# A change to a kernel

A Trainium2 kernel in raw Bass. Each change is traced through the code before it is run; then its result is given, and at the end why.

## The inputs

From the reference program:

~~~python
kernel_name = 'mk_lm_tower_d1_tok_ids256_r4_a9478b'
~~~

The reference program's inputs, by name, type and shape:

~~~text
x: int32 [128, 128]
L0_tok_emb_table: float32 [25001, 64]
L0_tok_geo_table: float32 [25001, 64]
L0_tok_visit_table: float32 [25001, 24]
L0_tok_w_item: float32 [64, 64]
L0_tok_b_item: float32 [64]
L0_tok_w_geo: float32 [64, 64]
L0_tok_b_geo: float32 [64]
L0_tok_w_visit: float32 [24, 64]
L0_tok_b_visit: float32 [64]
L0_tok_w_fuse: float32 [192, 64]
L0_tok_b_fuse: float32 [64]
L0_tok_ln_gamma: float32 [64]
L0_tok_ln_beta: float32 [64]
L0_attn_Wq: float32 [64, 64]
L0_attn_bq: float32 [64]
L0_attn_Wk: float32 [64, 64]
L0_attn_bk: float32 [64]
L0_attn_Wv: float32 [64, 64]
L0_attn_bv: float32 [64]
L0_attn_Wo: float32 [64, 64]
L0_attn_bo: float32 [64]
L0_ffn_attention_mask: float32 [8, 1, 1, 1024]
L0_ffn_wr: float32 [64, 1]
L0_ffn_br: float32 [1]
L0_ffn_w1: float32 [64, 256]
L0_ffn_b1: float32 [256]
L0_ffn_w2: float32 [256, 64]
L0_ffn_b2: float32 [64]
~~~

## The kernel

This version passes the check below. Parts that the changes do not touch are left out, as marked.

~~~python
from contextlib import ExitStack
import concourse.bass as bass
from concourse import mybir
F32 = mybir.dt.float32
F32R = mybir.dt.float32r
BF16 = mybir.dt.bfloat16
I32 = mybir.dt.int32
ALU = mybir.AluOpType
ACT = mybir.ActivationFunctionType
AX = mybir.AxisListType.X
P = 128
D = 64
VD = 24
FEAT = 2 * D + VD
HEADS = 4
HD = D // HEADS
HID = 4 * D
GB = 4
NG = P // GB
GT = GB * P
KEEP = P // 2 - 1
LN_EPS = 1e-5
SCALE = HD ** -0.5
LOWEST = -3.0e38
FIRST = 4
TAIL = P - GB * 4
PARTS = ((0, TAIL), (TAIL, P))
DVE_SUMS = ((0, 16), (16, 8), (24, 16), (40, 8), (48, 8), (56, 8), (TAIL, 8), (P - GB, GB))
POOL_SUMS = ((64, 8), (72, 8), (80, 8), (88, 8), (96, 8), (104, 8), (TAIL + 8, 4))
ACT_SCALES = (2, 5)
STORES = "DPDDPDDPPPDPDPD"
SPLIT_ROUNDS = 4
_COLS = [
# ... lines 34 to 43 left out
PACKED = _at
SPLIT = COL["w_1"][1]
def build(nc, ids, table, packed, out):
    with ExitStack() as ctx:
        def sb(name, shape, dt=F32):
            return ctx.enter_context(nc.sbuf_tensor(name, shape, dt))
        def sem(name):
            return ctx.enter_context(nc.semaphore(name))
# ... lines 52 to 69 left out
        R = sb("R", [P, P, D])
        Y = sb("Y", [P, P, D])
        W = sb("W", [P, P])
        idx = [sb(f"idx{p}", [P, GB], I32) for p in range(2)]
        G = [sb(f"G{p}", [P, GB, FEAT]) for p in range(2)]
# ... lines 75 to 97 left out
        V = [sb(f"V{p}", [P, GB, HEADS, HD + 1]) for p in range(2)]
# ... lines 99 to 119 left out
        bank = [ctx.enter_context(nc.psum_tensor(f"bank{n}", [P, 512], F32)) for n in range(8)]
# ... lines 121 to 126 left out
        gathered = [sem(f"gathered{p}") for p in range(2)]
        k_pair_in = [sem(f"k_pair_in{p}") for p in range(2)]
        q_bd_in = [sem(f"q_bd_in{p}") for p in range(2)]
        S = {n: sem(n) for n in (
            "idx_ready", "gv_ready", "gt_ready", "vt_ready", "gt_out", "vt_out", "ig_ready", "vi_ready",
            "cat_ready", "catv_ready", "fu_ready", "fused_ready", "ft_ready",
            "st1_ready", "mv1_ready", "rs1_ready", "rm1_ready", "t1_ready",
            "u0_ready", "u_ready", "h1_ready", "st2_ready", "mv2_ready", "rs2_ready", "x2_ready",
            "x2h_ready", "x2s_ready", "xt_ready", "x2t_ready", "q_ready", "k_ready", "v_ready",
            "qm_ready", "qs_ready", "kh_ready", "kl_ready", "v_lo_ready", "v_out", "k_bd_in",
            "s_ready", "max_ready", "mt_ready", "max_t_ready", "max_row_in", "st_ready",
            "prob_ready", "pv_ready", "rsum_ready", "o_ready", "ot_ready", "o_t_ready", "wo_ready",
            "h2_ready", "st3_ready", "mv3_ready", "rs3_ready", "x3_ready", "x3h_ready",
            "x3s_ready", "xw_ready", "w_ready", "r_ready", "x3t_ready", "x3t_out", "f1_ready",
            "hid_ready", "f2_ready", "y_ready",
        )}
        wT_ready, topk_step, coefT_ready, cT_ready, coef_ready = (
            sem(n) for n in ("wT_ready", "topk_step", "coefT_ready", "cT_ready", "coef_ready"))
        scaled, summed, pool_scaled, pool_summed = (
            sem(n) for n in ("scaled", "summed", "pool_scaled", "pool_summed"))
        act_scaled = sem("act_scaled")
        stored = sem("stored")
        passed = sem("passed")
        def wait(eng, name, per, g, k=None, alone=False):
            k = per if k is None else k
            if type(g) is int:
                if g < 0:
                    return
                if g >= NG:
                    g, k = NG - 1, per
            eng.wait_ge(S[name], g * per + k)
            if alone and type(g) is not int:
                eng.sem_inc(passed, 1)
        def on(g):
            return type(g) is not int or 0 <= g < NG
        def of(tile, g):
            return tile[:, bass.ds(g * GB, GB)]
        def pipeline(eng, step, ahead=2):
            turns = (NG - ahead - FIRST) // 2
            for i in range(-2, FIRST):
                step(i, i % 2, i // 2)
            with eng.Fori(0, turns) as t:
                for odd in range(2):
                    step(t * 2 + (FIRST + odd), odd, t + FIRST // 2)
            for i in range(FIRST + 2 * turns, NG + 2):
                step(i, i % 2, i // 2)
        def late(i):
            return type(i) is int and i >= NG
        def ffn_bank(d, n):
            return bank[2 - n] if late(d + 1) else bank[7 - n]
        def wo_bank(e):
            return bank[3] if late(e + 1) else bank[6]
        block = ctx.enter_context(nc.Block())
        @block.sync
        def _(sp):
            sp.dma_start(ids_sb[:, :], ids).then_inc(ids_in, 16)
            sp.dma_start(wt[:, :], packed).then_inc(consts_in, 16)
            sp.wait_ge(zeros_ready, 4)
            sp.wait_ge(bd_zeros_ready, 1)
            def step(i, odd, half):
                b, c = i + 1, i
                if on(c):
                    wait(sp, "max_t_ready", 1, c)
                    wait(sp, "st_ready", GB, c - 1)
                    sp.dma_start(max_row[0:1, :, :].rearrange("p b (h q) -> p (b h) q", h=HEADS
                                                              ).bitcast(F32),
                                 max_t[:, :].bitcast(F32)).then_inc(S["max_row_in"], 16)
                if on(b):
                    wait(sp, "kh_ready", 1, b)
                    wait(sp, "s_ready", GB, b - 1)
                    for h in range(HEADS):
                        rows = slice(32 * h, 32 * h + 32)
# ... lines 199 to 203 left out
                    for pair in range(2):
                        rows = slice(64 * pair, 64 * pair + 64)
                        sp.dma_start(k_pair[1 - odd][0:64, pair, :].bitcast(F32),
                                     k_hi[1 - odd][rows, :].bitcast(F32)
                                     ).then_inc(k_pair_in[1 - odd], 16)
                    wait(sp, "qs_ready", 1, b)
                    for h in range(HEADS):
                        rows = slice(32 * h, 32 * h + 32)
# ... lines 212 to 224 left out
            def store(first, count):
                sp.dma_start(out[first:first + count, :, :].rearrange("b t d -> t b d"),
                             R[:, first:first + count, :]).then_inc(stored, 16)
# ... lines 228 to 239 left out
        def _(pool):
            def fetch(g, par):
                pool.tensor_copy(idx[par][:, :], of(idx_all, g)).then_inc(S["idx_ready"], 1)
                wait(pool, "idx_ready", 1, g, alone=True)
                wait(pool, "gt_ready", 1, g - 2, alone=True)
                wait(pool, "gv_ready", 1, g - 2, alone=True)
                wait(pool, "u_ready", 1, g - 2, alone=True)
                for b in range(GB):
                    pool.indirect_dma_start(
                        G[par][:, b, :], None, table,
                        bass.IndirectOffsetOnAxis(ap=idx[par][:, b:b + 1], axis=0),
                    ).then_inc(gathered[par], 16)
            def rstd(mv, rs, src, dst, g):
                wait(pool, src, 1, g, alone=True)
                pool.tensor_scalar(rs[:, :], mv[:, :, 1], LN_EPS, None, ALU.add
                                   ).then_inc(S[dst], 1)
                wait(pool, dst, 2, g, 1, alone=True)
                pool.tensor_tensor(rs[:, :], rs[:, :], minus_half[:, :], ALU.pow
                                   ).then_inc(S[dst], 1)
            def visit(g, par, g_half):
                pool.wait_ge(gathered[par], g_half * 64 + 64)
                wait(pool, "vt_ready", 1, g - 1, alone=True)
                pool.tensor_copy(gv[:, :, :], G[par][:, :, 2 * D:FEAT]).then_inc(S["gv_ready"], 1)
            pool.wait_ge(ids_ready, 2)
# ... lines 264 to 275 left out
            def add_routed(n):
                first, count = POOL_SUMS[n]
                part = slice(first, first + count)
                pool.tensor_tensor(Y[:, part, :], Y[:, part, :],
                                   coef[:, part].unsqueeze(2).to_broadcast([P, count, D]),
                                   ALU.mult).then_inc(pool_scaled, 1)
                pool.wait_ge(pool_scaled, n + 1)
                pool.tensor_tensor(R[:, part, :], R[:, part, :], Y[:, part, :], ALU.add
                                   ).then_inc(pool_summed, 1)
            def step(i, odd, half):
# ... lines 286 to 290 left out
                if on(d):
                    wait(pool, "x3_ready", 1, d, alone=True)
                    wait(pool, "w_ready", 1, d - 1, alone=True)
                    pool.tensor_tensor(xw[:, :, :], x3[:, :, :],
                                       w["wr"].unsqueeze(1).to_broadcast([P, GB, D]), ALU.mult
                                       ).then_inc(S["xw_ready"], 1)
                    pool.tensor_tensor(of(R, d), of(R, d), x3[:, :, :], ALU.add
                                       ).then_inc(S["r_ready"], 1)
                if on(a):
                    wait(pool, "h1_ready", 1, a - 1, alone=True)
                    pool.tensor_tensor(
                        u0[:, :, :], of(valid, a).unsqueeze(2).to_broadcast([P, GB, D]),
                        b_tenth[:, :].unsqueeze(1).to_broadcast([P, GB, D]), ALU.mult
                    ).then_inc(S["u0_ready"], 1)
                    wait(pool, "u0_ready", 1, a, alone=True)
                    pool.tensor_tensor(u[:, :, :], u0[:, :, :], G[odd][:, :, 0:D], ALU.add
                                       ).then_inc(S["u_ready"], 1)
                if on(nxt):
                    visit(nxt, 1 - odd, half + 1 + odd)
                if on(a):
                    rstd(mv1, rs1, "mv1_ready", "rs1_ready", a)
                    wait(pool, "rs1_ready", 2, a, alone=True)
                    pool.tensor_tensor(rs1[:, :], rs1[:, :], of(valid, a), ALU.mult
                                       ).then_inc(S["rm1_ready"], 1)
                if on(a):
                    rstd(mv2, rs2, "mv2_ready", "rs2_ready", a)
                if type(i) is int and i >= NG - 1:
                    pool.wait_ge(coef_ready, 1)
                    wait(pool, "y_ready", 1, TAIL // GB - 1)
                    for n in {NG - 1: (0,), NG: (1,), NG + 1: (2, 3, 4, 5)}[i]:
                        add_routed(n)
            pipeline(pool, step, ahead=3)
            pool.wait_ge(coef_ready, 2)
            wait(pool, "y_ready", 1, NG - 2)
            add_routed(len(POOL_SUMS) - 1)
        @block.scalar
        def _(act):
            def scale_routed(n):
                act.wait_ge(coef_ready, 1)
                wait(act, "y_ready", 1, TAIL // GB - 1)
                first, count = DVE_SUMS[n]
                for q in range(first, first + count):
                    last = act.activation(Y[:, q, :], Y[:, q, :], ACT.Copy, scale=coef[:, q:q + 1])
                last.then_inc(act_scaled, 1)
            act.wait_ge(consts_ready, 1)
            act.wait_ge(zeros_ready, 3)
            def attention_out(e):
                wait(act, "ot_ready", 1, e)
                wait(act, "wo_ready", 1, e - 1)
                act.activation(o_t[:, :], bank[5][:, 0:GT // 2].bitcast(BF16), ACT.Copy
                               ).then_inc(S["o_t_ready"], 1)
            def step(i, odd, half):
                a, b, c, e, d = i + 2, i + 1, i, i - 1, i - 2
                if on(a):
                    wait(act, "gt_ready", 1, a)
                    act.activation(ig_in[:, :], bank[4][:, :], ACT.Copy).then_inc(S["gt_out"], 1)
                    wait(act, "vt_ready", 1, a)
                    act.activation(vi_in[0:GB * VD, :], bank[5][0:GB * VD, 0:P], ACT.Copy
                                   ).then_inc(S["vt_out"], 1)
                    wait(act, "ig_ready", 1, a)
                    act.activation(cat[:, :], bank[6][:, :], ACT.Gelu, bias=w["b_ig"]
                                   ).then_inc(S["cat_ready"], 1)
                    wait(act, "vi_ready", 1, a)
                    act.activation(catv[:, :], bank[7][:, 0:2 * P], ACT.Gelu, bias=w["b_vi"]
                                   ).then_inc(S["catv_ready"], 1)
                if on(a):
                    wait(act, "fu_ready", 1, a)
                    wait(act, "ft_ready", 1, a - 1)
                    act.activation(fused[:, :], bank[6][:, 0:2 * P], ACT.Gelu, bias=w["b_fu"]
                                   ).then_inc(S["fused_ready"], 1)
                if on(b):
                    wait(act, "xt_ready", 1, b)
                    wait(act, "v_ready", 1, b - 1)
                    act.activation(x2t[:, :], bank[4][:, :], ACT.Copy).then_inc(S["x2t_ready"], 1)
# ... lines 365 to 369 left out
                if on(b):
                    wait(act, "q_ready", 1, b)
                    wait(act, "qs_ready", 1, b - 1)
                    act.activation(q_mask[:, :].bitcast(F32R), bank[4][:, :], ACT.Identity,
                                   bias=bq_lo[:, :], scale=w["lo_row"]).then_inc(S["qm_ready"], 1)
                if late(i):
                    scale_routed(ACT_SCALES[i - NG])
                if on(d):
                    wait(act, "x3t_ready", 1, d)
                    act.activation(x3t[:, :], ffn_bank(d, 0)[:, :], ACT.Copy
                                   ).then_inc(S["x3t_out"], 1)
# ... lines 381 to 389 left out
                if on(d):
                    wait(act, "f2_ready", 1, d - 1)
                    for m in range(2):
                        wait(act, "f1_ready", 2, d, m + 1)
                        act.activation(hid[:, m, :], ffn_bank(d, m)[:, :], ACT.Gelu_apprx_tanh,
                                       bias=w["b_1"][:, m:m + 1]).then_inc(S["hid_ready"], 1)
                for s in range(GB):
                    if on(c):
                        wait(act, "pv_ready", 1, c - 1)
                        wait(act, "st_ready", GB, c, s + 1)
                        act.activation(prob[:, s, :, :].rearrange("p h q -> p (h q)"),
                                       bank[s][:, :], ACT.Exp, scale=SCALE
                                       ).then_inc(S["prob_ready"], 1)
                    if s == 0 and on(e) and not late(i):
                        attention_out(e)
            pipeline(act, step)
        @block.vector
        def _(dve):
            dve.wait_ge(ids_in, 16)
            dve.tensor_scalar(idx_all[:, :], ids_sb[:, :], 0, 25000, ALU.max, ALU.min
                              ).then_inc(ids_ready, 1)
            dve.tensor_scalar(valid[:, :], ids_sb[:, :], 0, None, ALU.not_equal
                              ).then_inc(ids_ready, 1)
            dve.memset(ones_r[:, :].bitcast(F32), 1.0)
# ... lines 414 to 417 left out
            dve.tensor_copy(ident_bf[:, :], ident)
            dve.tensor_scalar(g_tenth[:, :], w["gamma"], 0.1, None, ALU.mult)
            dve.tensor_scalar(b_tenth[:, :], w["beta"], 0.1, None, ALU.mult)
            dve.tensor_tensor(bq_lo[:, :], w["b_q"], w["lo_row"], ALU.mult).then_inc(topk_step, 1)
            dve.wait_ge(topk_step, 1)
# ... lines 423 to 441 left out
            def stats(src, st, done, g):
                for b in range(GB):
                    last = dve.bn_stats(st[:, b, :], src(b))
                last.then_inc(S[done], 1)
            def moments(st, mv, st_done, mv_done, g):
                wait(dve, st_done, 1, g, alone=True)
                for b in range(GB):
                    last = dve.bn_aggr(mv[:, b, :], st[:, b, :])
                last.then_inc(S[mv_done], 1)
            def normalize(dst, src, mv, rs, done, g):
                for b in range(GB):
                    last = dve.tensor_scalar(dst[:, b, :], src(b), mv[:, b, 0:1], rs[:, b:b + 1],
                                             ALU.subtract, ALU.mult)
                last.then_inc(S[done], 1)
            def split_hi(dst, src, done):
                dve.tensor_copy(dst[:, :, 0, :], src[:, :, :]).then_inc(S[done], 1)
            def split_lo(dst, src, hi_done, done, g):
                wait(dve, hi_done, 1, g)
                dve.tensor_tensor(dst[:, :, 1, :], src[:, :, :], dst[:, :, 0, :].bitcast(F32),
                                  ALU.subtract).then_inc(S[done], 1)
            def kept(g):
                return lambda s: R[:, bass.ds(g * GB + s, 1), :].rearrange("p b d -> p (b d)")
            ft = bank[5][:, 0:GB * D].rearrange("p (b d) -> p b d", b=GB)
            n = [setup_steps]
            def done(ins):
                n[0] += 1
                ins.then_inc(topk_step, 1)
                dve.wait_ge(topk_step, n[0])
            def take_weights(part):
                rows = slice(0, PARTS[part][1] - PARTS[part][0])
                dve.wait_ge(wT_ready, part + 1)
                done(dve.tensor_scalar(wt_rank[rows, :], bank[4 * (1 - part)][rows, 0:P],
                                       w["br"][rows, :], None, ALU.add))
            def rounds(part, r0, r1):
                rows = slice(0, PARTS[part][1] - PARTS[part][0])
                for r in range(r0, r1):
                    src = left if r else wt_rank
                    done(dve.max(top[rows, :], src[rows, :]))
                    done(dve.match_replace(left[rows, :], top[rows, :], src[rows, :], LOWEST))
            def select(part):
                rows = slice(0, PARTS[part][1] - PARTS[part][0])
                done(dve.max(top[rows, :], left[rows, :]))
                least = top[rows, KEEP % 8 - 1:KEEP % 8]
                dve.tensor_scalar(over[rows, :], wt_rank[rows, :], least, None, ALU.is_gt)
                done(dve.tensor_scalar(equal[rows, :], wt_rank[rows, :], least, None,
                                       ALU.is_equal))
                dve.tensor_reduce(room[rows, :], over[rows, :], AX, ALU.add, negate=True)
                done(dve.tensor_tensor_scan(order[rows, :], ones_r[rows, :].bitcast(F32),
                                            equal[rows, :], 0.0, ALU.mult, ALU.add))
                done(dve.tensor_scalar(room[rows, :], room[rows, :], float(KEEP), None, ALU.add))
                done(dve.scalar_tensor_tensor(order[rows, :], order[rows, :], room[rows, :],
                                              equal[rows, :], ALU.is_le, ALU.mult))
# ... lines 494 to 496 left out
            def take_coef(part):
                dve.wait_ge(cT_ready, part + 1)
                first, end = PARTS[part]
                dve.tensor_copy(coef[:, first:end], bank[4][:, 0:end - first]
                                ).then_inc(coef_ready, 1)
                dve.wait_ge(coef_ready, part + 1)
            def add_routed(n):
                first, count = DVE_SUMS[n]
                part = slice(first, first + count)
                if n in ACT_SCALES:
                    dve.wait_ge(act_scaled, ACT_SCALES.index(n) + 1)
                else:
                    dve.tensor_tensor(Y[:, part, :], Y[:, part, :],
                                      coef[:, part].unsqueeze(2).to_broadcast([P, count, D]),
                                      ALU.mult).then_inc(scaled, 1)
                    dve.wait_ge(scaled, n + 1 - sum(m < n for m in ACT_SCALES))
                dve.tensor_tensor(R[:, part, :], R[:, part, :], Y[:, part, :], ALU.add
                                  ).then_inc(summed, 1)
            def ffn_out(d):
                wait(dve, "f2_ready", 1, d)
                dve.tensor_tensor(
                    of(Y, d), ffn_bank(d, 0)[:, 0:GB * D].rearrange("p (b d) -> p b d", b=GB),
                    w["b2"].unsqueeze(1).to_broadcast([P, GB, D]), ALU.add
                ).then_inc(S["y_ready"], 1)
            def maxima(c, seqs):
                for s in seqs:
                    wait(dve, "s_ready", GB, c, s + 1)
                    dve.tensor_reduce(neg_max[:, HEADS * s:HEADS * s + HEADS],
                                      bank[s][:, :].rearrange("p (h k) -> p h k", h=HEADS),
                                      AX, ALU.max, negate=True).then_inc(S["max_ready"], 1)
            def step(i, odd, half):
                a, b, c, e, d = i + 2, i + 1, i, i - 1, i - 2
                if on(d):
                    wait(dve, "wo_ready", 1, d)
                    dve.tensor_tensor(of(R, d), of(R, d),
                                      wo_bank(d)[:, 0:GB * D].rearrange("p (b d) -> p b d", b=GB),
                                      ALU.add).then_inc(S["h2_ready"], 1)
                if on(b):
                    moments(st2, mv2, "st2_ready", "mv2_ready", b)
                if on(d):
                    wait(dve, "h2_ready", 1, d, alone=True)
                    stats(kept(d), st3, "st3_ready", d)
                if on(c):
                    maxima(c, (0,))
                if on(d):
                    moments(st3, mv3, "st3_ready", "mv3_ready", d)
                if on(c):
                    maxima(c, (1,))
                if type(i) is int and i == NG - 2:
                    take_weights(0)
                if on(b):
                    wait(dve, "rs2_ready", 2, b)
                    normalize(x2, kept(b), mv2, rs2, "x2_ready", b)
                    wait(dve, "x2_ready", 1, b)
                    wait(dve, "xt_ready", 1, b - 1)
                    split_hi(x2s, x2, "x2h_ready")
                    split_lo(x2s, x2, "x2h_ready", "x2s_ready", b)
                if on(c):
                    maxima(c, (2, 3))
                if late(i):
                    add_routed(1 if i == NG else 4)
                if on(d):
                    wait(dve, "rs3_ready", 2, d)
                    wait(dve, "r_ready", 1, d - 1)
                    normalize(x3, kept(d), mv3, rs3, "x3_ready", d)
                    wait(dve, "x3_ready", 1, d)
                    wait(dve, "x3t_ready", 1, d - 1)
                    split_hi(x3s, x3, "x3h_ready")
                    split_lo(x3s, x3, "x3h_ready", "x3s_ready", d)
                if on(e):
                    pv = bank[5][:, 0:GB * HEADS * (HD + 1)].rearrange(
                        "p (b h d) -> p b h d", b=GB, h=HEADS)
                    wait(dve, "pv_ready", 1, e)
                    dve.reciprocal(rsum[:, :, :], pv[:, :, :, HD]).then_inc(S["rsum_ready"], 1)
                    wait(dve, "rsum_ready", 1, e)
                    wait(dve, "ot_ready", 1, e - 1)
                    dve.tensor_tensor(
                        o[:, :, 0:D].rearrange("p b (h d) -> p b h d", h=HEADS), pv[:, :, :, 0:HD],
                        rsum[:, :, :].unsqueeze(3).to_broadcast([P, GB, HEADS, HD]), ALU.mult
                    ).then_inc(S["o_ready"], 1)
                if on(b):
                    wait(dve, "qm_ready", 1, b)
                    if on(c):
                        dve.wait_ge(q_bd_in[odd], half * 128 + 128)
                    wait(dve, "s_ready", GB, b - 1)
                    dve.scalar_tensor_tensor(q_s[:, :], bank[4][:, :], w["b_q"], q_mask[:, :],
                                             ALU.add, ALU.subtract).then_inc(S["qs_ready"], 1)
                if on(a):
                    wait(dve, "ft_ready", 1, a, alone=True)
                    stats(lambda s: ft[:, s, :], st1, "st1_ready", a)
                if on(b):
                    wait(dve, "kh_ready", 1, b)
                    if on(b - 2):
                        dve.wait_ge(k_pair_in[1 - odd], (half + odd) * 64)
                    dve.scalar_tensor_tensor(k_lo[1 - odd][:, :], bank[3][:, :], w["b_k"],
                                             k_hi[1 - odd][:, :].bitcast(F32),
                                             ALU.add, ALU.subtract).then_inc(S["kl_ready"], 1)
                if on(a):
                    moments(st1, mv1, "st1_ready", "mv1_ready", a)
                    wait(dve, "mv1_ready", 1, a)
                    for s in range(GB):
                        last = dve.scalar_tensor_tensor(t1[:, s, :], ft[:, s, :], mv1[:, s, 0:1],
                                                        g_tenth[:, :], ALU.subtract, ALU.mult)
                    last.then_inc(S["t1_ready"], 1)
                if on(b):
                    wait(dve, "v_ready", 1, b)
                    wait(dve, "pv_ready", 1, b - 2)
                    v_new = V[1 - odd][:, :, :, 0:HD]
                    v_ps = bank[4][:, :].rearrange("p (b k h d) -> p b k h d", b=GB, k=2, h=HEADS)
                    dve.tensor_tensor(
                        v_new, v_ps[:, :, 1],
                        w["bv"].rearrange("p (h d) -> p h d", h=HEADS).unsqueeze(1).to_broadcast(
                            [P, GB, HEADS, HD]), ALU.add).then_inc(S["v_lo_ready"], 1)
                if on(d):
                    wait(dve, "xw_ready", 1, d)
                    dve.tensor_reduce(of(W, d), xw[:, :, :], AX, ALU.add
                                      ).then_inc(S["w_ready"], 1)
                if on(b):
                    wait(dve, "v_lo_ready", 1, b)
                    dve.tensor_tensor(v_new, v_new, v_ps[:, :, 0], ALU.add
                                      ).then_inc(S["v_out"], 1)
                if on(a):
                    wait(dve, "t1_ready", 1, a)
                    wait(dve, "u_ready", 1, a)
                    wait(dve, "rm1_ready", 1, a)
                    for s in range(GB):
                        last = dve.scalar_tensor_tensor(kept(a)(s), t1[:, s, :], rs1[:, s:s + 1],
                                                        u[:, s, :], ALU.mult, ALU.add)
                    last.then_inc(S["h1_ready"], 1)
                if on(a):
                    wait(dve, "h1_ready", 1, a, alone=True)
                    stats(kept(a), st2, "st2_ready", a)
                if type(i) is int and i == NG - 2:
                    rounds(0, 0, SPLIT_ROUNDS)
                if type(i) is int and i == NG - 1:
                    rounds(0, SPLIT_ROUNDS, KEEP // 8)
                    select(0)
                if type(i) is int and i == NG - 1:
                    take_coef(0)
                    wait(dve, "r_ready", 1, TAIL // GB - 1)
                    add_routed(0)
                if on(d) and not late(i):
                    ffn_out(d)
                if type(i) is int and i == NG:
                    add_routed(2)
                    add_routed(3)
            pipeline(dve, step)
            take_weights(1)
            rounds(1, 0, KEEP // 8)
            select(1)
            ffn_out(NG - 2)
            add_routed(5)
            take_coef(1)
            wait(dve, "r_ready", 1, NG - 1)
            add_routed(6)
            ffn_out(NG - 1)
            wait(dve, "y_ready", 1, NG - 1)
            add_routed(7)
        @block.tensor
        def _(pe):
            pe.wait_ge(consts_ready, 1)
            pe.wait_ge(zeros_ready, 3)
            mm = nc.tensor.matmul
            def attention_t(e):
                wait(pe, "o_ready", 1, e)
                wait(pe, "t1_ready", 1, e + 3)
                for s in range(GB):
                    last = mm(bank[5][:, s * P // 2:(s + 1) * P // 2].bitcast(BF16),
                              o[:, s, :], ident_bf[:, :], start=True, stop=True,
                              is_transpose=True)
                last.then_inc(S["ot_ready"], 1)
            def project(e):
                wait(pe, "o_t_ready", 1, e)
                if late(e + 1):
                    wait(pe, "prob_ready", GB, e)
                else:
                    wait(pe, "hid_ready", 2, e - 1)
                for s in range(GB):
                    for n in range(3):
                        last = mm(wo_bank(e)[:, s * D:(s + 1) * D],
                                  o_t[0:D + 1, s * P:(s + 1) * P], wo_part[0:D + 1, n, :],
                                  start=(n == 0), stop=(n == 2))
                last.then_inc(S["wo_ready"], 1)
            def ffn_second(d):
                wait(pe, "hid_ready", 2, d)
                for s in range(GB):
                    for m in range(2):
                        last = mm(ffn_bank(d, 0)[:, s * D:(s + 1) * D],
                                  hid[:, m, s * P:(s + 1) * P], w["w_2"][:, m * D:(m + 1) * D], start=(m == 0), stop=(m == 1))
                last.then_inc(S["f2_ready"], 1)
            def weights_t(part):
                first, end = PARTS[part]
                wait(pe, "w_ready", 1, end // GB - 1)
                wait(pe, "v_out", 1, NG - 2 + part)
                mm(bank[4 * (1 - part)][0:end - first, 0:P], W[:, first:end], ident,
                   start=True, stop=True, is_transpose=True).then_inc(wT_ready, 1)
            def coefficients(part):
                rows = slice(0, PARTS[part][1] - PARTS[part][0])
                pe.wait_ge(coefT_ready, part + 1)
                mm(bank[4][:, rows], coef_t[rows, :], ident[rows, rows],
                   start=True, stop=True, is_transpose=True).then_inc(cT_ready, 1)
            def values(e, odd, seqs):
                for s in seqs:
                    for h in range(HEADS):
                        at = (s * HEADS + h) * (HD + 1)
                        last = mm(bank[5][:, at:at + HD + 1], prob[:, s, h, :],
                                  V[1 - odd][:, s, h, :], start=True, stop=True)
                return last
            def scores_t(c, odd, seqs):
                for s in seqs:
                    tok = slice(s * P, (s + 1) * P)
                    mm(bank[s][:, :], ones_r[:, :], max_row[:, s, :], start=True, stop=False)
                    for pair in range(2):
                        last = mm(bank[s][:, pair * 2 * P:(pair + 1) * 2 * P],
                                  k_pair[odd][:, pair, tok],
                                  q_bd[odd][:, s, pair, :, :].rearrange("p h q -> p (h q)"),
                                  start=False, stop=(pair == 1))
                    last.then_inc(S["st_ready"], 1)
            def step(i, odd, half):
                a, b, c, e, d = i + 2, i + 1, i, i - 1, i - 2
                if type(i) is int and i == NG - 2:
                    weights_t(0)
                if type(i) is int and i == NG + 1:
                    weights_t(1)
                if on(a):
                    pe.wait_ge(gathered[odd], (half + 1) * 64 + 64)
                    wait(pe, "v_out", 1, a - 2)
                    for s in range(GB):
                        last = mm(bank[4][:, s * P:(s + 1) * P], G[odd][:, s, 0:2 * D], ident,
                                  start=True, stop=True, is_transpose=True)
                    last.then_inc(S["gt_ready"], 1)
                if on(a):
                    wait(pe, "gv_ready", 1, a)
                    wait(pe, "t1_ready", 1, a - 1)
                    wait(pe, "o_t_ready", 1, a - 4)
                    mm(bank[5][0:GB * VD, 0:P], gv[:, :, :].rearrange("p b d -> p (b d)"), ident,
                       start=True, stop=True, is_transpose=True).then_inc(S["vt_ready"], 1)
                if on(c):
                    wait(pe, "k_bd_in", 64, c)
                    wait(pe, "qs_ready", 1, c)
                    for s in range(GB):
                        wait(pe, "prob_ready", GB, c - 1, s + 1)
                        mm(bank[s][:, :], q_s[:, s * P:(s + 1) * P],
                           k_bd[:, s, :, :].rearrange("p h k -> p (h k)"), start=True, stop=True
                           ).then_inc(S["s_ready"], 1)
                if on(a):
                    wait(pe, "gt_out", 1, a)
                    wait(pe, "h2_ready", 1, a - 4)
                    mm(bank[6][:, :], w["w_ig"], ig_in[:, :], start=True, stop=True
                       ).then_inc(S["ig_ready"], 1)
                if on(e):
                    wait(pe, "prob_ready", GB, e)
                    wait(pe, "v_out", 1, e)
                    wait(pe, "vt_out", 1, e + 3)
                    values(e, odd, (0,))
                if on(a):
                    wait(pe, "vt_out", 1, a)
                    wait(pe, "y_ready", 1, a - 5)
                    for n in range(2):
                        last = mm(bank[7][:, n * P:(n + 1) * P],
                                  w["w_vi"][0:GB * VD, n * P:(n + 1) * P], vi_in[0:GB * VD, :],
                                  start=True, stop=True)
                    last.then_inc(S["vi_ready"], 1)
                if on(e):
                    values(e, odd, (1,))
                if on(a):
                    wait(pe, "catv_ready", 1, a)
                    mm(bank[6][:, 0:2 * P], w["w_fv"], catv[:, :], start=True, stop=False)
                    for n, wf in enumerate(("w_fe", "w_fo")):
                        last = mm(bank[6][:, 0:2 * P], w[wf],
                                  cat[:, :].rearrange("p (r s q) -> p s r q", r=2, s=2)[:, n],
                                  start=False, stop=(n == 1))
                    last.then_inc(S["fu_ready"], 1)
                if on(b):
                    wait(pe, "x2s_ready", 1, b)
                    wait(pe, "gt_out", 1, b + 1)
                    for s in range(GB):
                        last = mm(bank[4][:, s * P:(s + 1) * P],
                                  x2s[:, s, :, :].rearrange("p k d -> p (k d)").bitcast(F32),
                                  ident, start=True, stop=True, is_transpose=True)
                    last.then_inc(S["xt_ready"], 1)
                if on(e):
                    values(e, odd, (2,))
                if on(c):
                    wait(pe, "max_ready", GB, c)
                    mm(bank[0][:, 0:P], neg_max[:, :], ident, start=True, stop=True,
                       is_transpose=True).then_inc(S["mt_ready"], 1)
                if on(b):
                    wait(pe, "x2t_ready", 1, b)
                    mm(bank[4][:, :], hi["w_q"], x2t[:, :], start=True, stop=False)
                    mm(bank[4][:, :], lo["w_q"], x2t[:, :], start=False, stop=True
                       ).then_inc(S["q_ready"], 1)
                if on(e):
                    values(e, odd, (3,)).then_inc(S["pv_ready"], 1)
                if on(d):
                    wait(pe, "x3s_ready", 1, d)
                    wait(pe, "catv_ready", 1, d + 4)
                    for s in range(GB):
                        last = mm(ffn_bank(d, 0)[:, s * P:(s + 1) * P],
                                  x3s[:, s, :, :].rearrange("p k d -> p (k d)").bitcast(F32),
                                  ident, start=True, stop=True, is_transpose=True)
                    last.then_inc(S["x3t_ready"], 1)
                if on(b):
                    wait(pe, "max_ready", GB, b - 1)
                    mm(bank[3][:, :], hi["w_k"], x2t[:, :], start=True, stop=False)
                    mm(bank[3][:, :], lo["w_k"], x2t[:, :], start=False, stop=True
                       ).then_inc(S["k_ready"], 1)
                if on(e) and late(i):
                    attention_t(e)
                    project(e)
                if type(i) is int and i == NG + 1:
                    ffn_second(NG - 2)
                if on(a):
                    wait(pe, "fused_ready", 1, a)
                    wait(pe, "o_ready", 1, a - 3)
                    for n in range(2):
                        last = mm(bank[5][:, n * P:(n + 1) * P], fused[:, n * P:(n + 1) * P],
                                  ident, start=True, stop=True, is_transpose=True)
                    last.then_inc(S["ft_ready"], 1)
                if on(d):
                    wait(pe, "x3t_out", 1, d)
                    wait(pe, "fused_ready", 1, d + 4)
                    for m in range(2):
                        cols = slice(m * P, (m + 1) * P)
                        mm(ffn_bank(d, m)[:, :], hi["w_1"][:, cols], x3t[:, :],
                           start=True, stop=False)
                        mm(ffn_bank(d, m)[:, :], lo["w_1"][:, cols], x3t[:, :],
                           start=False, stop=True
                           ).then_inc(S["f1_ready"], 1)
                if on(c):
                    wait(pe, "max_row_in", 16, c)
                    pe.wait_ge(q_bd_in[odd], half * 128 + 128)
                    pe.wait_ge(k_pair_in[odd], half * 64 + 64)
                    scores_t(c, odd, (0,))
                if on(b):
                    wait(pe, "qs_ready", 1, b)
                    for s in range(GB):
                        last = mm(bank[4][:, s * P:(s + 1) * P], x2t[:, s * P:(s + 1) * P],
                                  v_parts[:, :, :].rearrange("p k d -> p (k d)"),
                                  start=True, stop=True)
                    last.then_inc(S["v_ready"], 1)
                if on(c):
                    scores_t(c, odd, (1, 2))
                    if type(c) is int and c == NG - 1:
                        coefficients(0)
                    wait(pe, "kl_ready", 1, c + 1)
                    scores_t(c, odd, (3,))
                if on(e) and not late(i):
                    attention_t(e)
                if on(d) and not late(i):
                    ffn_second(d)
                if on(e) and not late(i):
                    project(e)
            pipeline(pe, step)
            coefficients(1)
            ffn_second(NG - 1)
def kernel(x, L0_tok_emb_table, L0_tok_geo_table, L0_tok_visit_table, L0_tok_w_item,
# ... lines 854 to 862 left out
    def per_head(wt):
        wt = wt.reshape(wt.shape[0], HEADS, 1, HD)
        return np.broadcast_to(wt, (wt.shape[0], HEADS, 2, HD)).reshape(wt.shape[0], P)
# ... lines 866 to 895 left out
    }
    nc = bacc.Bacc("TRN2", target_bir_lowering=False, num_devices=1)
    args = [nc.dram_tensor(n, a.shape, mybir.dt.from_np(a.dtype), kind="ExternalInput").ap()
            for n, a in arrays.items()]
    out = nc.dram_tensor("out", (P, P, D), F32, kind="ExternalOutput").ap()
# ... lines 901 to 904 left out
~~~

## The check

Each version is built for the chip and then run in the instruction-level simulator with its race detector on. The run must end, and the outputs must be finite and agree with the reference within bounds. A version can fail by a data race, a semaphore race, a deadlock, NaN or inf, wrong values, a read of memory that it has not written, or a refusal by the build. The simulator fills memory that was never written with NaN and refuses most reads of bytes that still belong to an earlier tile. The race detector takes semaphore waits and drains, with what follows from them, as order. Queue order serves between TensorE's matmuls and transposes, except in the row-tile case below; on another engine it does not order a compute instruction's write after an earlier compute instruction's read, whatever the distance. It also counts as data races, when nothing orders them, two engines on one PSUM bank and 32-partition quadrant, reads included; two matmuls from different row tiles of one tiling mode into one bank and quadrant; and two Pool instructions in which different Q7 cores both read or both write the same 16 partitions, the cores being counted from each operand's start partition. A wait on an engine's compute instruction covers its earlier compute instructions. Most reads of SBUF or PSUM bytes last written under another tensor's name are refused, padding included.

## Change 1, to the kernel above

~~~diff
--- before.py
+++ after.py
@@ -157,6 +157,9 @@
             eng.wait_ge(S[name], g * per + k)
             if alone and type(g) is not int:
                 eng.sem_inc(passed, 1)
+        def ends(eng, name, per, g, k=None, alone=False):
+            if type(g) is int:
+                wait(eng, name, per, g, k, alone)
         def on(g):
             return type(g) is not int or 0 <= g < NG
         def of(tile, g):
@@ -548,7 +551,7 @@
                     wait(dve, "rs2_ready", 2, b)
                     normalize(x2, kept(b), mv2, rs2, "x2_ready", b)
                     wait(dve, "x2_ready", 1, b)
-                    wait(dve, "xt_ready", 1, b - 1)
+                    ends(dve, "xt_ready", 1, b - 1)
                     split_hi(x2s, x2, "x2h_ready")
                     split_lo(x2s, x2, "x2h_ready", "x2s_ready", b)
                 if on(c):
@@ -557,10 +560,10 @@
                     add_routed(1 if i == NG else 4)
                 if on(d):
                     wait(dve, "rs3_ready", 2, d)
-                    wait(dve, "r_ready", 1, d - 1)
+                    ends(dve, "r_ready", 1, d - 1)
                     normalize(x3, kept(d), mv3, rs3, "x3_ready", d)
                     wait(dve, "x3_ready", 1, d)
-                    wait(dve, "x3t_ready", 1, d - 1)
+                    ends(dve, "x3t_ready", 1, d - 1)
                     split_hi(x3s, x3, "x3h_ready")
                     split_lo(x3s, x3, "x3h_ready", "x3s_ready", d)
                 if on(e):
@@ -569,7 +572,7 @@
                     wait(dve, "pv_ready", 1, e)
                     dve.reciprocal(rsum[:, :, :], pv[:, :, :, HD]).then_inc(S["rsum_ready"], 1)
                     wait(dve, "rsum_ready", 1, e)
-                    wait(dve, "ot_ready", 1, e - 1)
+                    ends(dve, "ot_ready", 1, e - 1)
                     dve.tensor_tensor(
                         o[:, :, 0:D].rearrange("p b (h d) -> p b h d", h=HEADS), pv[:, :, :, 0:HD],
                         rsum[:, :, :].unsqueeze(3).to_broadcast([P, GB, HEADS, HD]), ALU.mult
@@ -578,7 +581,7 @@
                     wait(dve, "qm_ready", 1, b)
                     if on(c):
                         dve.wait_ge(q_bd_in[odd], half * 128 + 128)
-                    wait(dve, "s_ready", GB, b - 1)
+                    ends(dve, "s_ready", GB, b - 1)
                     dve.scalar_tensor_tensor(q_s[:, :], bank[4][:, :], w["b_q"], q_mask[:, :],
                                              ALU.add, ALU.subtract).then_inc(S["qs_ready"], 1)
                 if on(a):
@@ -600,7 +603,7 @@
                     last.then_inc(S["t1_ready"], 1)
                 if on(b):
                     wait(dve, "v_ready", 1, b)
-                    wait(dve, "pv_ready", 1, b - 2)
+                    ends(dve, "pv_ready", 1, b - 2)
                     v_new = V[1 - odd][:, :, :, 0:HD]
                     v_ps = bank[4][:, :].rearrange("p (b k h d) -> p b k h d", b=GB, k=2, h=HEADS)
                     dve.tensor_tensor(
@@ -616,8 +619,8 @@
                     dve.tensor_tensor(v_new, v_new, v_ps[:, :, 0], ALU.add
                                       ).then_inc(S["v_out"], 1)
                 if on(a):
-                    wait(dve, "t1_ready", 1, a)
-                    wait(dve, "u_ready", 1, a)
+                    ends(dve, "t1_ready", 1, a)
+                    ends(dve, "u_ready", 1, a)
                     wait(dve, "rm1_ready", 1, a)
                     for s in range(GB):
                         last = dve.scalar_tensor_tensor(kept(a)(s), t1[:, s, :], rs1[:, s:s + 1],
@@ -658,7 +661,7 @@
             pe.wait_ge(zeros_ready, 3)
             mm = nc.tensor.matmul
             def attention_t(e):
-                wait(pe, "o_ready", 1, e)
+                ends(pe, "o_ready", 1, e)
                 wait(pe, "t1_ready", 1, e + 3)
                 for s in range(GB):
                     last = mm(bank[5][:, s * P // 2:(s + 1) * P // 2].bitcast(BF16),
@@ -668,9 +671,9 @@
             def project(e):
                 wait(pe, "o_t_ready", 1, e)
                 if late(e + 1):
-                    wait(pe, "prob_ready", GB, e)
+                    ends(pe, "prob_ready", GB, e)
                 else:
-                    wait(pe, "hid_ready", 2, e - 1)
+                    ends(pe, "hid_ready", 2, e - 1)
                 for s in range(GB):
                     for n in range(3):
                         last = mm(wo_bank(e)[:, s * D:(s + 1) * D],
@@ -727,13 +730,13 @@
                     last.then_inc(S["gt_ready"], 1)
                 if on(a):
                     wait(pe, "gv_ready", 1, a)
-                    wait(pe, "t1_ready", 1, a - 1)
+                    ends(pe, "t1_ready", 1, a - 1)
                     wait(pe, "o_t_ready", 1, a - 4)
                     mm(bank[5][0:GB * VD, 0:P], gv[:, :, :].rearrange("p b d -> p (b d)"), ident,
                        start=True, stop=True, is_transpose=True).then_inc(S["vt_ready"], 1)
                 if on(c):
                     wait(pe, "k_bd_in", 64, c)
-                    wait(pe, "qs_ready", 1, c)
+                    ends(pe, "qs_ready", 1, c)
                     for s in range(GB):
                         wait(pe, "prob_ready", GB, c - 1, s + 1)
                         mm(bank[s][:, :], q_s[:, s * P:(s + 1) * P],
@@ -745,13 +748,13 @@
                     mm(bank[6][:, :], w["w_ig"], ig_in[:, :], start=True, stop=True
                        ).then_inc(S["ig_ready"], 1)
                 if on(e):
-                    wait(pe, "prob_ready", GB, e)
-                    wait(pe, "v_out", 1, e)
-                    wait(pe, "vt_out", 1, e + 3)
+                    ends(pe, "prob_ready", GB, e)
+                    ends(pe, "v_out", 1, e)
+                    ends(pe, "vt_out", 1, e + 3)
                     values(e, odd, (0,))
                 if on(a):
                     wait(pe, "vt_out", 1, a)
-                    wait(pe, "y_ready", 1, a - 5)
+                    ends(pe, "y_ready", 1, a - 5)
                     for n in range(2):
                         last = mm(bank[7][:, n * P:(n + 1) * P],
                                   w["w_vi"][0:GB * VD, n * P:(n + 1) * P], vi_in[0:GB * VD, :],
@@ -769,7 +772,7 @@
                     last.then_inc(S["fu_ready"], 1)
                 if on(b):
                     wait(pe, "x2s_ready", 1, b)
-                    wait(pe, "gt_out", 1, b + 1)
+                    ends(pe, "gt_out", 1, b + 1)
                     for s in range(GB):
                         last = mm(bank[4][:, s * P:(s + 1) * P],
                                   x2s[:, s, :, :].rearrange("p k d -> p (k d)").bitcast(F32),
@@ -790,14 +793,14 @@
                     values(e, odd, (3,)).then_inc(S["pv_ready"], 1)
                 if on(d):
                     wait(pe, "x3s_ready", 1, d)
-                    wait(pe, "catv_ready", 1, d + 4)
+                    ends(pe, "catv_ready", 1, d + 4)
                     for s in range(GB):
                         last = mm(ffn_bank(d, 0)[:, s * P:(s + 1) * P],
                                   x3s[:, s, :, :].rearrange("p k d -> p (k d)").bitcast(F32),
                                   ident, start=True, stop=True, is_transpose=True)
                     last.then_inc(S["x3t_ready"], 1)
                 if on(b):
-                    wait(pe, "max_ready", GB, b - 1)
+                    ends(pe, "max_ready", GB, b - 1)
                     mm(bank[3][:, :], hi["w_k"], x2t[:, :], start=True, stop=False)
                     mm(bank[3][:, :], lo["w_k"], x2t[:, :], start=False, stop=True
                        ).then_inc(S["k_ready"], 1)
@@ -815,7 +818,7 @@
                     last.then_inc(S["ft_ready"], 1)
                 if on(d):
                     wait(pe, "x3t_out", 1, d)
-                    wait(pe, "fused_ready", 1, d + 4)
+                    ends(pe, "fused_ready", 1, d + 4)
                     for m in range(2):
                         cols = slice(m * P, (m + 1) * P)
                         mm(ffn_bank(d, m)[:, :], hi["w_1"][:, cols], x3t[:, :],
~~~

### Trace

1. Hunks in order, all inside `build`.
 - New helper `ends` calls `wait` only if `type(g) is int`. Inside `Fori` the index is symbolic, so there each replaced wait vanishes. In unrolled steps (i = -2..3 and the last ones) it stays.
 - DVE: `xt_ready` b-1 (x2s), `r_ready` d-1 (x3), `x3t_ready` d-1 (x3s), `ot_ready` e-1 (o), `s_ready` b-1 (q_s), `pv_ready` b-2 (V), `t1_ready` a and `u_ready` a (t1, u).
 - PE helpers: `o_ready` e (o, bank 5), `prob_ready` e or `hid_ready` e-1 (bank 6).
 - PE step: `t1_ready` a-1 (bank 5), `qs_ready` c (q_s), `prob_ready` e, `v_out` e, `vt_out` e+3 (prob, V, bank 5), `y_ready` a-5 (bank 7), `gt_out` b+1 (bank 4), `catv_ready` d+4 (bank 7), `max_ready` b-1 (bank 3), `fused_ready` d+4 (banks 6 and 7).

2. Loop range. NG = 32 and for ahead=2 `turns` = (32-2-4)//2 = 13, so symbolic steps are i = 4..29. There a=i+2, b=i+1, c=i, e=i-1, d=i-2. All stages are on, and `late` is False for a symbolic index. At i=4: a=6, b=5, c=4, e=3, d=2.

3. DVE `xt_ready` b-1 before `split_hi(x2s...)`. Can DVE overwrite x2s while PE transposes the previous group? At i=4 group 4 matters. In step 3 DVE ran `wait(dve, "qm_ready", 1, b)` with b=4; ACT made qm after `q_ready` 4, whose matmuls follow the xt transposes in PE order. Ordered.

4. DVE `r_ready` d-1 before `normalize(x3...)`. Pool reads x3 of group d-1 in its R add. Pool's opening step lines are left out, but printed uses fit a=i+2, d=i-2. In the previous step Pool issues the R add first, then `rstd(mv2, rs2, ..., a)`, which is the rs2 of this step's b. DVE executed `wait(dve, "rs2_ready", 2, b)` above, and a wait on an engine's compute instruction covers its earlier compute instructions. The order survives.

5. DVE `x3t_ready` d-1. The previous step ended in `ffn_out(d)`, which waits `f2_ready` for what is now d-1; on PE that comes after the x3t transposes. At i=4 the previous step is the integer 3 with d=1, which also runs `ffn_out`. Closed.

6. DVE `ot_ready` e-1, `s_ready` b-1, `pv_ready` b-2.
 - `wait(dve, "pv_ready", 1, e)` stands just above; PE issues `values(e, odd, (3,))` after the previous step's `attention_t(e-1)`, so o is free.
 - b-1 = c, and `maxima(c, (2, 3))` has waited `s_ready` up to its fourth count.
 - b-2 = e, the same `pv_ready` e again.

7. DVE `t1_ready` a, a read after write on one engine. The Trainium skill's VectorE page warns that no same-engine read after write is safe without a semaphore. Is there another? `wait(dve, "v_lo_ready", 1, b)` stands between; that increment comes from a DVE instruction issued after the t1 loop, so the wait covers t1. For u, `rm1_ready` a remains, and Pool issues rm1 after the u add. Both hold.

8. PE helpers. `attention_t` keeps `t1_ready` e+3 = a, which DVE makes after `o_ready` e in the same step; o and the pv reads of bank 5 are covered. `project` symbolically takes the else branch, `hid_ready` for e-1 = d, and `ffn_second(d)` just before it waits that same value. Covered.

9. PE `t1_ready` a-1 before the vt transpose into bank 5. The previous step's `attention_t` waited `t1_ready` for (i-2)+3 = i+1 = a-1. At i=4 that was integer step 3, waiting t1 of group 5. Closed. `qs_ready` c: the previous step waited it before the v matmuls (b was then i). Closed.

10. Three waits before `values(e, odd, (0,))`. `prob_ready` GB, e: the scores loop waited `prob_ready` GB, c-1, s+1 for s up to 3, and c-1 = e. `v_out` e: `wait(pe, "v_out", 1, a - 2)` waited for c, which is later. Both are implied.

11. `vt_out` e+3 = i+2 = a. Does anything else order ACT's read of bank 5 before values(e) writes it?
 - Writer in this step: `mm(bank[5][0:GB * VD, 0:P], gv...)` gives `vt_ready` a.
 - Reader: ACT `act.activation(vi_in[0:GB * VD, :], bank[5][0:GB * VD, 0:P], ACT.Copy)` gives `vt_out` a. It is issued after `gt_out` a and waits `vt_ready` a.
 - Overwriter: `values(e, odd, (0,))` writes bank 5 columns 0..67 (4 heads of 17) on 128 partitions, overlapping partitions 0..95, columns 0..67 of the read.
 - The remaining `wait(pe, "vt_out", 1, a)` stands after this call, before the vi matmuls.

12. PE waits reached before that write at i=4: gathered 6, `v_out` 4, `gv_ready` 6, `o_t_ready` 2, `k_bd_in` 4, `prob_ready` 3, `gt_out` 6, `h2_ready` 2. To cover the copy, one must descend from an ACT instruction at or after `vt_out` 6.
 - `gt_out` 6 is the ACT instruction just before the copy, so it covers only what precedes it.
 - `prob_ready` 3 and `o_t_ready` 2 come from ACT step 3, before the copy.
 - `h2_ready` 2 is DVE's first instruction of step 4 and waits `wo_ready` 2 from PE step 3.
 - `v_out` 4 is DVE step 3; `k_bd_in` 4 rests on k of group 4, handled in step 3 (its DMA lines are partly left out, yet PE waits for it just after issuing vt, and b = 4 is SP's step 3).
 - `gv_ready` 6 precedes the vt transpose itself.
 None reaches the copy. The PE write and the ACT read of bank 5 are unordered on trips 4..29. The Trainium skill's PSUM page says that two engines on one bank and quadrant collide, with no arbitration.

13. Remaining places. `y_ready` a-5 = d-1: `h2_ready` d, waited before the ig matmul, follows the previous step's `ffn_out` in DVE order. `gt_out` b+1 = a, `catv_ready` d+4 = a, `max_ready` b-1 = c and `fused_ready` d+4 = a are each waited earlier in the same PE step, by the ig, fv, mt and ft code. All four hold.

14. Weighing. No wait was added that could block, and no operand changed, so neither a hang nor a refusal is suggested. One removed wait is not implied: `vt_out` e+3, whose twin comes only after the first values matmuls. ACT's copy may usually finish in time, since score and ig matmuls lie between, but nothing orders it, and a detector working from waits should report a race on bank 5 in the first loop trip.

Verdict before the run: it fails with a data race (chance of passing: 5 in 100).

### Result

The version failed with a data race.

~~~text
PsumBankConflict: PSUM bank conflict (core 0): PE WRITE(bank5) and the earlier Activation READ(bank5) both use PSUM bank 5, partitions 0-31, and nothing orders them: the earlier instruction is Activation instruction #76 and engine PE is only synchronized with Activation instructions through #75.
Prior Instruction I-1082 : ACT Activation wait:S[vt_ready]>=R[Activation_tmp_1077] out=[dt.float32@vi_in_set:[[128, 96], [1, 128]]] in=[dt.float32@bank5_set:[[512, 96], [1, 128]], 0, 1, 0] func=ActivationFunctionType.Copy  update:S[vt_out]++1
Current Instruction I-3012 :  PE Matmult out=[dt.float32@bank5_set:[[512, 128], [1, 17]]] in=[dt.float32@V1_set:[[272, 128], [1, 17]], dt.float32@prob_set:[[2048, 128], [1, 128]]] start_tensor_calc=True stop_tensor_calc=True tile_size=(128, 128) tile_position=(0, 0) 
~~~

## Trying a fix

Steps 11 and 12 found this fault. Activation instruction #76 (I-1082) is the bank5 copy into `vi_in`; PE's I-3012 is a values matmul. Synchronization only through #75 leaves the copy uncovered, so `vt_out` e + 3 must wait unconditionally before `values(e, odd, (0,))`.

~~~diff
--- before.py
+++ after.py
@@ -751,5 +751,5 @@
                     ends(pe, "prob_ready", GB, e)
                     ends(pe, "v_out", 1, e)
-                    ends(pe, "vt_out", 1, e + 3)
+                    wait(pe, "vt_out", 1, e + 3)
                     values(e, odd, (0,))
                 if on(a):
~~~

On every loop trip PE again waits for the copy of group e + 3 = a before values overwrites bank 5. ACT's copy needs only `vt_ready` a, already issued by PE, so no cycle forms; the kernel before the change ran with this wait. The other thinned waits follow from later or equal waits. The main risk is a second race hidden behind this first report, perhaps through a left-out line. Chance of passing: 91 in 100.

The patched version passed the check.

The pass confirms that the restored wait closes the bank 5 race, and the check found no second one; the patched version was not run on a chip. It cures the fault and gives up one line of the change: the first values matmuls cannot overlap ACT's copy. The forecast's "needs only `vt_ready` a" is false: ACT first waits `gt_ready` a and issues the `ig_in` copy.

## Why change 1 failed

The deciding rule is in the check's text and on the Trainium skill's PSUM page: a PE write and an ACT read of one bank and quadrant need a wait between them. Before the change, `wait(pe, "vt_out", 1, e + 3)` gave that order in every loop step. The page measures such overlap as an error with mostly wrong reads; how often a chip would meet it was not run.

The trace in hindsight. Steps 11 and 12 decided it, and they hold: the overwritten columns, the twin wait placed too late, and `gt_out` covering only up to the instruction before the copy. The recount holds too: 13 turns, i = 4..29, 17 columns per head, 96 partitions.

Three details need correction. Step 12 writes "trips 4..29": those are the step numbers i, and the 13 trips run two steps each. Step 1 puts `prob_ready` e at bank 6: that branch runs only when `late(e + 1)`, where `wo_bank(e)` is bank 3. Step 7 states its page too strongly, since one intervening DVE operation also removed the stale read measured there.

The patched version keeps every other `ends` of the change, on DVE and on PE, so its pass supports the conclusions of steps 3 to 10 and 13 together; none of those removals was run alone. Step 4 rests partly on Pool's left-out opening lines, though the printed `visit` and parity arguments fit its indices. Step 12's `k_bd_in` clause rests on partly left-out DMA lines.

To carry over. When waits are removed as implied, check that the covering wait comes before the guarded write in the writing engine's program, and that the signal it waits for is ordered after the access being guarded against, which in PSUM means any other engine's access to the same bank and quadrant. A wait placed after the write, or a signal from the instruction before the reader, does not by itself give that order.
